# A change to a kernel

A Trainium2 kernel in raw Bass. Each change is traced through the code before it is run; then its result is given, and at the end why.

## The inputs

The reference program's inputs, by name, type and shape:

~~~text
x: float32 [64, 64, 128]
ctx_1024: float32 [64, 64, 128]
mask_Bx1x1xS2_bf1: bool [64, 1, 1, 64]
g_xattn: float32 [2]
g_ffn: float32 [2]
L0_xattn_Wq: float32 [128, 128]
L0_xattn_bq: float32 [128]
L0_xattn_Wqa: float32 [128, 16]
L0_xattn_bqa: float32 [16]
L0_xattn_Wk: float32 [128, 128]
L0_xattn_bk: float32 [128]
L0_xattn_Wka: float32 [128, 16]
L0_xattn_bka: float32 [16]
L0_xattn_Wv: float32 [128, 128]
L0_xattn_bv: float32 [128]
L0_xattn_Wt: float32 [128, 128]
L0_xattn_bt: float32 [128]
L0_xattn_Wp: float32 [128, 128]
L0_xattn_bp: float32 [128]
L0_ffn_W_router: float32 [128, 8]
L0_ffn_b_router: float32 [8]
L0_ffn_W1: float32 [8, 128, 512]
L0_ffn_b1: float32 [8, 512]
L0_ffn_W2: float32 [8, 512, 128]
L0_ffn_b2: float32 [8, 128]
L1_xattn_Wq: float32 [128, 128]
L1_xattn_Wk: float32 [128, 128]
L1_xattn_Wv: float32 [128, 128]
L1_xattn_Wo: float32 [128, 128]
L1_ffn_router_w: float32 [8, 128]
L1_ffn_w1: float32 [8, 128, 512]
L1_ffn_w2: float32 [8, 512, 128]
~~~

## The kernel

This version passes the check below. Parts that the changes do not touch are left out, as marked.

~~~python
from contextlib import ExitStack
import concourse.bass as bass
from concourse import mybir
ALU = mybir.AluOpType
ACT = mybir.ActivationFunctionType
F32 = mybir.dt.float32
F16 = mybir.dt.float16
U32 = mybir.dt.uint32
I32 = mybir.dt.int32
U8 = mybir.dt.uint8
AX = mybir.AxisListType.X
ds = bass.ds
P = 128
D = 128
SEQ = 64
NB = 64
NTOK = NB * SEQ
NT = NTOK // P
CT_TILES = 4
CHUNK = CT_TILES * P
NC = NTOK // CHUNK
NP = NC // 2
CB = CHUNK // SEQ
H, DH = 16, 8
HP = H // 2
HG = 4
E, FF, TOPK = 8, 512, 2
# ... lines 28 to 49 left out
def bc(ap, axis, n):
    shape = list(ap.shape)
    shape.insert(axis, n)
    return ap.unsqueeze(axis).broadcast_to(shape)
def build(nc, A, out):
    ctx = ExitStack()
    with ctx:
        def sb(name, shape, dt=F32):
            return ctx.enter_context(nc.sbuf_tensor(name, shape, dt))
        def sem(name):
            return ctx.enter_context(nc.semaphore(name))
# ... lines 61 to 66 left out
        XN = sb("XN", [P, NT, D])
        W = sb("W", [P, 11, D])
        wq, wqT, wk, wkT, wv, wtT, wp, wq1T, wk1T, wv1T, wo1T = (W[:, i, :] for i in range(11))
        wa = sb("wa", [P, 2, H])
# ... lines 71 to 80 left out
        ident = sb("ident", [P, P])
        ident16 = sb("ident16", [P, P], F16)
        tri16 = sb("tri16", [P, P], F16)
        ones16 = sb("ones16", [P, P], F16)
        hmask = sb("hmask", [P, H])
# ... lines 86 to 106 left out
        sel16 = sb("sel16", [P, NT, E], F16)
        cum16 = sb("cum16", [P, E], F16)
# ... lines 109 to 115 left out
        pack = sb("pack", [P, 2, CT_TILES, TOPK, ROW16], F16)
        turn = sb("turn", [1, XS_LEAD])
        zrow = sb("zrow", [P, ROW16], F16)
# ... lines 119 to 139 left out
        mask16 = sb("mask16", [NT, P], F16)
        mask_bias = sb("mask_bias", [P, NT])
        w1h = sb("w1h", [P, E * FF], F16)
        w1l = sb("w1l", [P, E * FF], F16)
# ... lines 144 to 146 left out
        def at(kb, shape, dt=F32):
            size = {F32: 4, U32: 4, F16: 2}[dt]
            n = 1
            for s in shape:
                n *= s
            a = int(kb * 256)
            assert a + n * size // 4 <= WORK // 4, (kb, shape)
            v = work[:, a:a + n * size // 4]
            if dt is not F32:
                v = v.bitcast(dt)
            names = "abcdef"[:len(shape)]
            if len(shape) > 1:
                v = v.rearrange(f"p ({' '.join(names)}) -> p {' '.join(names)}",
                                **{k: s for k, s in zip(names[1:], shape[1:])})
            return v
# ... lines 162 to 166 left out
        w2blk = at(24, [NT, 2, H])
# ... lines 168 to 170 left out
        gp = at(76, [NB, H])
# ... lines 172 to 181 left out
        kb16 = at(84, [H])
# ... lines 183 to 185 left out
        smx = at(84.75, [H])
# ... lines 187 to 190 left out
        padt = at(94, [E, 2, ROW16], F16)
        b2b = at(104, [E * D])
        xin = at(0, [XS_LEAD, 2, ROW16], F16)
        xgT = at(8.25, [2, 2, TILE], F16)
        hid = at(10.25, [2, FC, TILE])
        yrow = at(18.5, [XS_LEAD, 2, D])
        yc = at(44, [4, CT_TILES, TOPK, D])
# ... lines 198 to 215 stand in the diff
        k16 = at(28, [NC, 2, CHUNK], F16)
        pack_more = at(4, [2, CT_TILES, TOPK, ROW16], F16)
        w1raw1 = w2[:, 3 * HG * CHUNK // 2:3 * HG * CHUNK // 2 + 2 * FF].rearrange("p (u n) -> p u n", u=2)
        pexp = XN[:, NT // 2:NT, :].rearrange("p (u t) d -> p u (t d)", u=2)
        PS = ctx.enter_context(nc.psum_tensor("PS", [P, 8, 512], F32))
# ... lines 221 to 246 left out
        zero, filled = sem("zero"), sem("filled")
# ... lines 248 to 257 left out
        before = [0, rounds[0]]
# ... lines 259 to 265 left out
        ones_in = sem("ones_in")
        qk_in = [sem(f"qk_in{u}") for u in range(2)]
        qm_in = [sem(f"qm_in{u}") for u in range(2)]
# ... lines 269 to 279 stand in the diff
        y_spare = [w1h[:, u * 2 * YCOLS:(u + 1) * 2 * YCOLS].bitcast(F32) for u in range(2)]
        y_spare.append(w1l[:, 2 * YCOLS:4 * YCOLS].bitcast(F32))
        y_spare.append(XN[:, NT - YCOLS // D:NT, :].rearrange("p t d -> p (t d)"))
# ... lines 283 to 301 left out
        def tiles(c):
            return slice(c * CT_TILES, (c + 1) * CT_TILES)
        def cols(c):
            return slice(c * CHUNK, (c + 1) * CHUNK)
        def pair(p):
            return slice(2 * p * CT_TILES, (2 * p + 2) * CT_TILES)
        def group(l, p):
            return pair(p) if l == 0 or p < NP - 1 else tiles(p + NP - 1)
        def group_of(l, c):
            return c // 2 if l == 0 or c < NC - 2 else c - NP + 1
# ... lines 312 to 338 left out
        CT_BANK, CT_PREV = (2, 3, 2, 3, 3, 3, 3, 3), (None, None, 0, 1, 3, 4, 5, 6)
        V_BANK, V_PREV = (5, 4, 5, 4, 4, 5, 4, 5), (None, None, 0, 1, 3, None, 4, 5)
        DE, DEE = D + E, D + 2 * E
# ... lines 342 to 348 stand in the diff
        RANK0, TOTAL0 = 320, 384
        def attended_ps(c):
            return banks(2 * (c % 2), 1024).rearrange("p (b n) -> p b n", b=2)[:, :, 0:2 * DEE]\
# ... lines 352 to 354 left out
        def chunk_at(g, lead):
            k, rest = divmod(g - lead, CT_TILES)
            return k if rest == 0 and 0 <= k < NC else None
        GROUPS = (NP, NP + 1)
# ... lines 359 to 362 left out
        def route_at(step, g):
            return [k for k, at_ in enumerate(ROUTE[step]) if at_ == g]
        def max_stored(engine):
            for term in range(2):
                diag = nmax_dram[term].rearrange("j b n -> (j b) n")[0:HG * HG:HG + 1, :]
                engine.dma_start(diag, nmaxT[64 * term:64 * term + 64, :]).then_inc(n_out, 16)
# ... lines 369 to 376 stand in the diff
            def then(ins):
                n[0] += 1
                ins.then_inc(pool_step, 1)
                pool.wait_ge(pool_step, n[0])
            g = nc.gpsimd
            g.memset(ident[:], 0.0)
# ... lines 383 to 390 left out
            for t in (ident, ident16):
# ... lines 392 to 395 left out
            then(g.affine_select(out=hmask[:], in_=hmask[:], compare_op=ALU.is_ge, fill=0.0, base=0,
                                 pattern=[[-DH, H]], channel_multiplier=1))
            g.affine_select(out=hmask[:], in_=hmask[:], compare_op=ALU.is_ge, fill=0.0, base=DH - 1,
                            pattern=[[DH, H]], channel_multiplier=-1)
# ... lines 400 to 410 left out
            g.memset(zrow[:], 0.0).then_inc(zero, 1)
# ... lines 412 to 423 left out
            def scatter(l, c, parts=range(CT_TILES), terms=range(TOPK)):
                pool.wait_ge(pack_lo, l * NC + c + 1)
                if 1 in terms:
                    pool.wait_ge(rt[l]["packed"], c + 1)
                pool.wait_ge(rt[l]["ranked"], group_of(l, c) + 1)
                for s in parts:
                    for k in terms:
                        T = c * CT_TILES + s
                        g.indirect_dma_start(xs[l], bass.IndirectOffsetOnAxis(adr_i[:, k, T:T + 1], 0),
                                             pack_of(l, c)[:, s, k, :].bitcast(U32), None)\
                            .then_inc(scat[l][SCAT[l][c]], 16)
            def experts(l):
                def step(i, q):
                    pool.wait_ge(ff["yrow"][q % 2], (i + before[l]) * (XS_LEAD // 2) + q // 2 + 1)
                    g.tensor_tensor(turn[:, q:q + 1], lane[0:1, :], lane[0:1, :], ALU.mult).then_inc(ff["turn"][0], 1)
# ... lines 439 to 444 left out
            g.tensor_copy(X[:, :, D:DE], bc(crow_lg, 1, NT))
            for e in range(E):
                pool.wait_ge(xn_done, e + 1)
                g.tensor_tensor(X[:, tiles(e), 0:D], X[:, tiles(e), 0:D], bc(crow, 1, CT_TILES), ALU.add).then_inc(x_plus, 1)
# ... lines 449 to 452 left out
            for c in range(NC):
                for k in range(TOPK):
                    scatter(0, c, terms=(k,))
            experts(0)
            for c in range(NC):
# ... lines 458 to 476 stand in the diff
            def head_gathered(q):
                for u in range(2):
                    g.indirect_dma_start(xin[:, q, u, :].bitcast(U32), None, xs[1][0:FIX0, :],
# ... lines 480 to 499 left out
        def _(sp):
            def parts_store(which, c, parts16, s_):
                for third, part in enumerate(QK_PARTS[which]):
# ... lines 503 to 521 left out
            sp.wait_ge(zero, 1)
            sp.dma_start(nmax_dram.rearrange("t j b n -> (t j b n)").rearrange("(p m n) -> p m n", p=P, m=2),
                         bc(zrow[:, 0:D * 2], 1, 2)).then_inc(filled, 16)
# ... lines 525 to 562 left out
            sp.dma_start(q3[96:97, :, :, :].rearrange("p u r n -> p (u r n)").rearrange("p (m n) -> p m n", n=P),
                         bc(ones16[0:1, :], 1, 2 * HG * CHUNK // P)).then_inc(ones_in, 16)
            sp.dma_start(k3[96:104, :, :, :].rearrange("p u r n -> p (u r n)").rearrange("p (m n) -> p m n", n=P),
                         bc(ones16[0:8, :], 1, 3 * HG * CHUNK // P)).then_inc(ones_in, 16)
            sp.wait_ge(mask_rows, 1)
            sp.dma_start(mask_dram, mask16[:]).then_inc(mask_out, 16)
            def blocks(dst, which, c, s_):
                for j in range(HG):
                    sp.dma_start(dst[j:QK_ROWS:HG, c % 2, j, :, :], qk_dram[which][c, j:QK_ROWS:HG]).then_inc(s_, 16)
            def load(c):
# ... lines 573 to 576 left out
                if c >= 3:
                    sp.wait_ge(st_ps, CT_TILES * (c - 2))
# ... lines 579 to 582 left out
                sp.dma_start(kmask[96:97, u, :, :, :].rearrange("o j r n -> o (j r) n"),
                             row.broadcast_to([1, H, CHUNK])).then_inc(qk_in[u], 16)
            def load_blocks(c):
                sp.wait_ge(q_blank, c % 2 + 1)
                if c >= 2:
                    sp.wait_ge(st_ps, CT_TILES * (c - 1))
                blocks(qmask, 0, c, qm_in[c % 2])
            def load_max(c):
# ... lines 591 to 593 left out
                if c >= 2:
                    sp.wait_ge(st_ps, CT_TILES * (c - 1))
# ... lines 596 to 623 left out
            sp.wait_ge(st_ps, NT)
# ... lines 625 to 638 left out
        def _(pe):
            t = nc.tensor
            def mm(o, lhsT, rhs, start=True, stop=True):
                return t.matmul(o, lhsT, rhs, start=start, stop=stop, skip_group_check=True)
# ... lines 643 to 650 left out
            mm(PS[:, 5, D:D + 1], wa32[:, 0, :, :].rearrange("p j h -> p (j h)"), bcol[:, 0:1]).then_inc(fold_ps, 1)
            def q_logits(c):
# ... lines 653 to 655 left out
                mm(PS[j:j + 32, 6 + c // 4, :], wqqa, xnT[:, cols(c)]).then_inc(soft["logits"], 1)
# ... lines 657 to 689 left out
            def pool_(r, a):
# ... lines 691 to 701 left out
                mm(PS[:, 4 + a, :], w, xp[:, a * 512:(a + 1) * 512]).then_inc(soft["projected"], 1)
# ... lines 703 to 716 left out
            def values(c):
# ... lines 718 to 720 left out
                mm(PS[:, V_BANK[c], :], wv, ctT[:, cols(c)]).then_inc(v_ps, 1)
# ... lines 722 to 734 left out
            def route_rank(l, p):
# ... lines 736 to 744 left out
                mm(o, tri16[:], sel, start=False).then_inc(rt[l]["rank"], 1)
            def route_total(l):
                pe.wait_ge(rt[l]["count"], GROUPS[l])
                mm(PS[:, BANK_RANK[l], TOTAL0:TOTAL0 + E], ones16[:], cum16[:]).then_inc(rt[l]["rank"], 1)
            def key_parts(c):
# ... lines 750 to 752 left out
                mm(PS[:, BANK_K[c % 2], :], wk1T, ctT[:, cols(c)]).then_inc(qk_ps, 1)
            for step, m, n in ORDER:
# ... lines 755 to 761 left out
                elif step == "weights":
                    weights_transposed(m, n)
                elif step == "pool":
                    pool_(m, n)
                elif step == "keys":
                    keys(m)
                elif step == "key_logits":
                    key_logits(m)
                elif step == "fold":
                    (fold_transposed, fold_router)[m]()
                elif step == "choose":
                    route_rank(0, m)
                elif step == "values":
                    values(m)
                elif step == "attend":
                    attended(m)
            def experts(l):
# ... lines 779 to 783 left out
                def gather(i, q):
# ... lines 785 to 790 left out
                    o = PS[:, v, 0:TILE].bitcast(F16).rearrange("p (h u n) -> p h u n", h=2, u=2)
# ... lines 792 to 795 left out
                def up(i, q, e):
# ... lines 797 to 799 left out
                    for c in range(FC):
                        o = PF[:, (2 + 2 * v) * 512 + c * TILE:(2 + 2 * v) * 512 + (c + 1) * TILE]
                        for k, (w, h) in enumerate(((w1h, 0), (w1h, 1), (w1l, 0))):
                            ins = mm(o, w[:, ds(e * FF + c * P, P)], xgT[:, v, h, :], start=k == 0, stop=k == 2)
                    ins.then_inc(f["up"][v], 1)
                def down(i, q, e):
# ... lines 806 to 808 left out
                    for u in range(2):
                        for c in range(FC):
                            ins = mm(PS[:, 6 + v, u * D:(u + 1) * D], hid[:, v, c, u * P:(u + 1) * P],
# ... lines 812 to 815 left out
                def round_(i, first, last):
                    for q in range(XS_LEAD):
# ... lines 818 to 821 left out
                        elif not last:
# ... lines 823 to 826 left out
                        elif not first:
# ... lines 828 to 839 left out
            t.transpose(PS[:, 4, 0:NT], mask_f[:], ident[0:NT, 0:NT]).then_inc(mask_T, 1)
            def query_transposed(c):
# ... lines 842 to 844 left out
                for s in range(CT_TILES):
                    ins = t.transpose(PS[:, BANK_X3[c % 2], s * P:(s + 1) * P], XN[:, c * CT_TILES + s, :], ident[:])
                ins.then_inc(x3t_ps, 1)
            def query_projected(c):
# ... lines 849 to 851 left out
                mm(PS[:, BANK_Q[c % 2], :], wq1T, xnT1[:, c % 2, :]).then_inc(qk_ps, 1)
                for s in range(CT_TILES):
                    T = c * CT_TILES + s
                    ins = mm(PS[:, BANK_LG, T * E:(T + 1) * E], xnT1[:, c % 2, s * P:(s + 1) * P], wrc[:, 1, :])
# ... lines 856 to 862 left out
            for p in range(NP - 1):
                query(p)
            def scores(T):
# ... lines 866 to 870 left out
                for b in range(2):
                    q_ = slice(s * P + b * SEQ, s * P + (b + 1) * SEQ)
                    for r in range(HG):
                        ins = mm(PF[b * SEQ:(b + 1) * SEQ, r * 256:(r + 1) * 256], q3[0:97, c % 2, r, q_],
                                 kmask[0:97, c % 2, :, r, q_])
                ins.then_inc(s_ps, 1)
            def scores_by_key(T):
                c, s = T // CT_TILES, T % CT_TILES
                if s == 0:
                    pe.wait_ge(qm_in[c % 2], 16 * HG * (c // 2 + 1))
                    pe.wait_ge(n_in, 16 * (c + 1))
                if T >= 1:
                    pe.wait_ge(p_done, T)
                for b in range(2):
                    q_ = slice(s * P + b * SEQ, s * P + (b + 1) * SEQ)
                    for r in range(HG):
                        ins = mm(PF[b * SEQ:(b + 1) * SEQ, 1024 + r * 256:1024 + (r + 1) * 256],
                                 k3[0:104, c % 3, r, q_], qmask[0:104, c % 2, :, r, q_])
# ... lines 889 to 912 stand in the diff
                    pe.wait_ge(x3_done, T)
                mm(PS[:, 6, 0:DE], oT[:, T % 2, :], wox[:]).then_inc(o_ps, 1)
            for g in range(G0, G1):
# ... lines 916 to 928 stand in the diff
                    project_heads(g - 4)
                k = chunk_at(g, 3 - LEAD)
                if k is not None:
# ... lines 932 to 935 left out
                    t.transpose(PS[:, 7, 0:P // 2].bitcast(F16), nmax16.rearrange("p k n -> p (k n)"), ident16[:])\
                        .then_inc(nT_ps, 1)
                k = chunk_at(g, -2)
                if k is not None:
                    pe.wait_ge(nT_sb, k + 1)
                    for s in range(CT_TILES):
                        T = k * CT_TILES + s
# ... lines 943 to 949 stand in the diff
        @block.scalar
        def _(act):
            a = nc.scalar
            act.wait_ge(w_in, 16 * NW)
            a.activation(gt[:], g4[:], ACT.Tanh).then_inc(gates, 1)
            def load(c):
                act.wait_ge(xt_ps, c + 1)
                a.activation(xnT[:, cols(c)], PS[:, XT_BANK[c], :], ACT.Copy).then_inc(xt_done, 1)
                act.wait_ge(c_ps, c + 1)
                a.activation(ctT[:, cols(c)], PS[:, CT_BANK[c], :], ACT.Copy).then_inc(c_done, 1)
            def fold_copied():
                act.wait_ge(fold_ps, 2)
                a.activation(foldT.rearrange("p i d -> p (i d)"), PS[:, 4, :], ACT.Copy).then_inc(gates, 1)
            def route_high(l, c):
# ... lines 964 to 966 left out
                a.activation(pack_of(l, c)[:, :, 0, 0:D], XN[:, slots(l, c), :], ACT.Copy).then_inc(pack_hi, 1)
            def route_copy(l, c):
                act.wait_ge(pack_lo, l * NC + c + 1)
                a.activation(pack_of(l, c)[:, :, 1, 0:2 * D], pack_of(l, c)[:, :, 0, 0:2 * D], ACT.Copy).then_inc(rt[l]["packed"], 1)
            def route_exp(l, p):
                act.wait_ge(gap, l * NP + p + 1)
                a.activation(wexp[:, group(l, p)], wdif[:, group(l, p)], ACT.Exp).then_inc(gap_exp, 1)
            for step, m, n in ORDER:
                half = slice(n * 512, (n + 1) * 512)
                if step == "load":
                    load(m)
                elif step == "exp":
                    act.wait_ge(soft["shifted"], 2 * m + n + 1)
                    a.activation(se[:, half], sl[:, half], ACT.Exp, scale=float(DH) ** -0.5).then_inc(soft["exp"], 1)
                elif step == "pooled":
                    act.wait_ge(soft["pooled"], 2 * m + n + 1)
                    a.activation(xp[:, half], PS[:, 2 + n, :], ACT.Copy).then_inc(soft["pooled_sb"], 1)
                elif step == "keys":
                    act.wait_ge(gsem["ps"], m + 1)
                    act.wait_ge(consts, 2)
                    a.activation(g32[:, m * NB // 2:(m + 1) * NB // 2, 0:H], PS[:, 2 + m, :].rearrange("p (b h) -> p b h", h=H),
                                 ACT.Copy).then_inc(gsem["sb"], 1)
                elif step == "fold" and m == 0:
                    fold_copied()
                elif step == "keyparts":
                    for c in (2 * m, 2 * m + 1):
                        act.wait_ge(qk_ps, c + 1)
                        act.wait_ge(soft["head_prod"], 4)
                        a.activation(k16[:, c, 0, :], PS[:, BANK_K[c % 2], :], ACT.Copy).then_inc(qk_hi, 1)
                elif step == "choose":
# ... lines 997 to 999 left out
                elif step == "rows":
# ... lines 1001 to 1023 left out
            a.activation(mask_bias[:], PS[:, 4, 0:NT], ACT.Copy).then_inc(mask_sb, 1)
            act.wait_ge(ff["stored"][XS_LEAD - 1], STORED * rounds[0])
            def blanked(m, s_):
                a.activation(m.rearrange("p j r n -> p (j r n)").rearrange("p (m n) -> p m n", n=2 * D),
                             bc(zrow[:, 0:2 * D], 1, HG * HG * CHUNK // (2 * D)), ACT.Copy).then_inc(s_, 1)
# ... lines 1029 to 1032 left out
            for p in range(NP):
                for c in (2 * p, 2 * p + 1):
# ... lines 1035 to 1037 left out
                    a.activation(xnT1[:, c % 2, :], PS[:, BANK_X3[c % 2], :], ACT.Copy).then_inc(x3t_sb, 1)
                for c in (2 * p, 2 * p + 1):
                    act.wait_ge(qk_ps, NC + c + 1)
                    a.activation(q16[c][:, 0, :], PS[:, BANK_Q[c % 2], :], ACT.Copy, scale=QK_SCALE[0])\
                        .then_inc(qk_hi, 1)
            act.wait_ge(mask_sb, 1)
            for g in range(G0, G1):
                T = g
# ... lines 1046 to 1068 stand in the diff
                    if k >= 1:
                        act.wait_ge(n_out, 32 * k)
                    a.activation(nmaxT, PS[:, 7, 0:P // 2].bitcast(F16), ACT.Copy).then_inc(nT_sb, 1)
# ... lines 1072 to 1075 left out
                k = chunk_at(g, -2)
                if k is not None:
                    act.wait_ge(v9_ps, k + 1)
                    act.wait_ge(blank, 1)
                    if k >= 2:
# ... lines 1081 to 1087 stand in the diff
                        act.wait_ge(q_blank, 1)
                        act.wait_ge(n_out, 32)
                        max_loaded(act, 0)
# ... lines 1091 to 1101 left out
        def _(dve):
            n = [0]
            v_ = nc.vector
            def link(ins):
                n[0] += 1
                ins.then_inc(dve_step, 1)
                dve.wait_ge(dve_step, n[0])
            def tt(o, x, y, op):
                return v_.tensor_tensor(o, x, y, op)
            def norm_scale(t):
# ... lines 1112 to 1121 left out
                link(v_.tensor_scalar(y.bitcast(I32), z.bitcast(I32), -1.0, float(0x5F3759DF), ALU.mult, ALU.add))
                for _ in range(3):
                    link(v_.scalar_tensor_tensor(out=z, in0=y, scalar=-0.5, in1=y, op0=ALU.mult, op1=ALU.mult))
                    link(tt(z, z, x, ALU.mult))
                    link(v_.scalar_tensor_tensor(out=y, in0=z, scalar=1.5, in1=y, op0=ALU.add, op1=ALU.mult))
            def norm_rows(t, slot, done):
                for s in range(t.stop - t.start):
                    T = t.start + s
                    ins = v_.tensor_scalar(XN[:, slot + s, :], X[:, T, 0:D], mv[:, T, 0:1], rstd[:, T:T + 1],
                                           ALU.subtract, ALU.mult)
                    if s % CT_TILES == CT_TILES - 1:
                        ins.then_inc(done, 1)
            def norm(t, slot, done):
                norm_scale(t)
                tt(std[:, t], nwt[:, 0, 0:t.stop - t.start], rstd[:, t], ALU.mult)
                norm_rows(t, slot, done)
            def split_w1(l, raw, e):
                dve.wait_ge(w1_in[l][e % 2], 16 * (e // 2 + 1))
                o = slice(e * FF, (e + 1) * FF)
                link(v_.tensor_scalar(w1h[:, o], raw[:, e % 2, :], WSCALE, None, ALU.mult))
                v_.scalar_tensor_tensor(out=w1l[:, o], in0=raw[:, e % 2, :], scalar=WSCALE, in1=w1h[:, o],
                                        op0=ALU.mult, op1=ALU.subtract).then_inc(w1_lo[l], 1)
            def load(c):
# ... lines 1145 to 1149 left out
                if c == 0:
                    dve.wait_ge(w_in, 16 * NW)
                    dve.wait_ge(consts, 1)
                    v_.tensor_copy(wa32[:, :, :, 0:H], bc(wa[:], 2, 4)).then_inc(fold_in, 1)
                    v_.tensor_scalar(centre, ident[:], 1 / D, None, ALU.subtract)
# ... lines 1155 to 1157 left out
                    v_.tensor_copy(wqqa[:, 0:H], PS[:, 4, 0:H])
                    v_.tensor_scalar(wtp[:, 0:D], PS[:, 4, D:2 * D], gt[:, 0:1], None, ALU.mult)
                    v_.tensor_scalar(wqp[:, 0:D], PS[:, 4, 2 * D:3 * D], gt[:, 0:1], None, ALU.mult)
                    v_.tensor_copy(wrc[:].rearrange("p l e -> p (l e)"), PS[:, 5, 2 * D:2 * D + 2 * E])
                    v_.tensor_scalar(wka_bk, wa32[:, 1, 0, :], bcol[:, 1:2], None, ALU.mult)
                    link(tt(crow, PS[:, 5, 0:D], bpb[:], ALU.add))
                    v_.tensor_scalar(crow, crow, gt[:, 0:1], None, ALU.mult)
# ... lines 1165 to 1174 left out
            def shift(r, a):
                half = slice(a * 512, (a + 1) * 512)
                g3 = sl[:, half].rearrange("p (g l) -> p g l", l=SEQ)
# ... lines 1178 to 1182 left out
                else:
                    dve.wait_ge(soft["logits"], NC + a + 1)
                    link(tt(g3, PS[:, 6 + a, :].rearrange("p (g l) -> p g l", l=SEQ),
                            bc(kb16[:, a * CB:(a + 1) * CB], 2, SEQ), ALU.add))
                link(v_.tensor_reduce(mx, g3, AX, ALU.max))
                tt(g3, g3, bc(mx, 2, SEQ), ALU.subtract).then_inc(soft["shifted"], 1)
            def weights(r, a):
                e3 = se[:, a * 512:(a + 1) * 512].rearrange("p (g l) -> p g l", l=SEQ)
                g_ = slice(a * CB, (a + 1) * CB)
                dve.wait_ge(soft["exp"], 2 * r + a + 1)
                link(v_.tensor_reduce(ssum[:, g_], e3, AX, ALU.add))
                link(v_.reciprocal(srec[:, g_], ssum[:, g_]))
                tt(e3, e3, bc(srec[:, g_], 2, SEQ), ALU.mult).then_inc(soft["weights"], 1)
            def weight_blocks(r, a):
                dve.wait_ge(soft["wT"], 2 * r + a + 1)
                dve.wait_ge(consts, 2)
                for hb in range(2):
                    ph = slice(hb * 64, hb * 64 + 64)
                    o = w2blk.rearrange("p (a j s) b h -> p a s j b h", a=2, j=4)[ph, a, :, :, hb, :]
                    i_ = PS[ph, a, :].rearrange("p (s j h) -> p s j h", s=4, j=4)[:, :, :, 0:H]
                    ins = v_.tensor_copy(o, i_)
                ins.then_inc(soft["blocks"], 1)
            def heads(r, a):
                dst, bias = ((pq, bcol[:, 0:1]), (pkv, bcol[:, 1:2]))[r]
                b_ = slice(a * NB // 2, (a + 1) * NB // 2)
                dve.wait_ge(soft["projected"], 2 * r + a + 1)
                p3 = prod.rearrange("p (b h) -> p b h", h=H)[:, b_, :]
                link(tt(p3, PS[:, 4 + a, :].rearrange("p (b h) -> p b h", h=H), bc(hmask[:], 1, NB // 2), ALU.mult))
# ... lines 1211 to 1213 left out
                if r == 0:
                    tt(gp[:, b_, :], bc(wa[:, 1, :], 1, NB // 2), bc(pq[:, b_], 2, H), ALU.mult).then_inc(gsem["moving"], 1)
# ... lines 1216 to 1218 left out
            def scaled_values(c):
# ... lines 1220 to 1222 left out
                v_.scalar_tensor_tensor(out=uT[:, c % 2, :].rearrange("p (b l) -> p b l", l=SEQ),
                                        in0=PS[:, V_BANK[c], :].rearrange("p (b l) -> p b l", l=SEQ),
                                        scalar=bcol[:, 2:3], in1=bc(pkv[:, c * CB:(c + 1) * CB], 2, SEQ),
                                        op0=ALU.add, op1=ALU.mult).then_inc(u_done, 1)
# ... lines 1227 to 1244 left out
            def route_choose(l, p):
# ... lines 1246 to 1256 left out
                tt(wdif[:, t], rmax[:, 2, t], rmax[:, 0, t], ALU.subtract).then_inc(gap, 1)
# ... lines 1258 to 1262 left out
            def route_rows(l, p):
# ... lines 1264 to 1266 left out
                tt(a_, PS[:, BANK_RANK[l], RANK0:RANK0 + width(t) * E].rearrange("p (s e) -> p s e", e=E),
                   bc(expert_row[:], 1, width(t)), ALU.add).then_inc(rt[l]["rank_read"], 1)
# ... lines 1269 to 1281 left out
            def route_weights(l, p):
                t = group(l, p)
                dve.wait_ge(gap_exp, l * NP + p + 1)
# ... lines 1285 to 1289 left out
            def route_table(l):
# ... lines 1291 to 1305 left out
                def count(B, at_, o_er, o_row, m):
# ... lines 1307 to 1309 left out
                    if o_row is not None:
                        link(tt(B, B, bc(jump[:], 1, m), ALU.mult))
# ... lines 1312 to 1317 left out
                else:
# ... lines 1319 to 1322 left out
                    link(v_.tensor_scalar(alt, er, float(P), float(FIX0), ALU.mult, ALU.add))
                    link(tt(alt, alt, row, ALU.subtract))
                    link(tt(alt, alt, er2, ALU.mult))
# ... lines 1326 to 1336 left out
            for step, m, a in ORDER:
                if step == "load":
                    load(m)
                elif step == "logits":
                    shift(m, a)
                elif step == "weights":
                    weights(m, a)
                elif step == "pool":
                    weight_blocks(m, a)
                elif step == "heads":
                    heads(m, a)
                elif step == "keys":
                    key_bias(m)
                elif step == "split":
                    split_w1(0, w1raw, m)
                elif step == "fold" and m == 1:
                    fold_logits()
                elif step == "table":
                    route_table(0)
                elif step == "route":
                    norm_scale(pair(m))
                elif step == "keyparts":
                    for c in (2 * m, 2 * m + 1):
                        dve.wait_ge(qk_hi, c + 1)
                        tt(k16[:, c, 1, :], PS[:, BANK_K[c % 2], :], k16[:, c, 0, :], ALU.subtract)\
                            .then_inc(qk_lo, 1)
                elif step == "choose":
# ... lines 1364 to 1366 left out
                elif step == "rows":
# ... lines 1368 to 1371 left out
                elif step == "scale":
                    scaled_values(m)
                elif step == "add":
                    residual(m)
            def parts_of_projection(c):
                dve.wait_ge(qk_hi, NC + c + 1)
                v_.scalar_tensor_tensor(out=q16[c][:, 1, :], in0=PS[:, BANK_Q[c % 2], :],
                                        scalar=QK_SCALE[0], in1=q16[c][:, 0, :],
                                        op0=ALU.mult, op1=ALU.subtract).then_inc(qk_lo, 1)
            def experts(l):
                f, i0 = ff, before[l]
                def parts(i, q):
# ... lines 1384 to 1386 left out
                    v_.tensor_copy(xgT[:, v, :, :].rearrange("p h n -> p (h n)"), PS[:, v, 0:TILE].bitcast(F16))\
                        .then_inc(f["xT_sb"][v], 1)
                def result(i, q):
# ... lines 1390 to 1395 left out
                    if l == 0:
                        e = dve.value_load(eidx_i[0:1, l, ds(i * XS_LEAD + q, 1)], min_val=0, max_val=E - 1)
                        tt(yrow[:, q, :, :], y, bc(b2b[:, ds(e * D, D)], 1, 2), ALU.add).then_inc(f["biased"][0], 1)
                        dve.wait_ge(f["biased"][0], i * XS_LEAD + q + 1)
                        y = yrow[:, q, :, :]
                    for u in range(2):
                        w = xin[:, q, u, :].bitcast(F32)[:, D + 1:D + 2]
                        ins = v_.tensor_scalar(yrow[:, q, u, :], y[:, u, :], w, None, ALU.mult)
                    ins.then_inc(f["yrow"][v], 1)
                def round_(i, first, last):
                    for q in range(XS_LEAD):
                        if q < XS_LEAD - 1:
                            parts(i, q + 1)
                        elif not last:
# ... lines 1410 to 1412 left out
                        elif not first:
# ... lines 1414 to 1436 left out
            link(v_.tensor_copy(mask_f[:], mask_u8[:]))
            v_.tensor_scalar(mask16[:], mask_f[:], -1.0, -MASKED, ALU.add, ALU.mult)
            link(v_.tensor_scalar(mask_f[:], mask_f[:], -1.0, None, ALU.add))
# ... lines 1440 to 1449 stand in the diff
                    combine(0, c)
                dve.wait_ge(x_ff[0], 2 * p + 2)
                norm(pair(p), pair(p).start, xn3)
# ... lines 1453 to 1455 left out
            for g in range(G0, G1):
                k = g + LEAD - 1
                if k in (0, 1):
                    parts_of_projection(NC - 2 + k)
# ... lines 1460 to 1493 stand in the diff
                    dve.wait_ge(s_ps, T + 1)
                    v_.tensor_reduce(rmaxq[:, c % 2, s, :], banks(0, 1024).rearrange("p (h k) -> p h k", h=H),
                                     AX, ALU.max).then_inc(s_max, 1)
                    if s == CT_TILES - 1:
# ... lines 1498 to 1500 left out
                        link(v_.tensor_scalar(nmax.rearrange("p (j r s) -> p s r j", j=HG, r=HG),
                                              rmaxq[:, c % 2, :, :].rearrange("p s (r j) -> p s r j", r=HG),
                                              -1.0, None, ALU.mult))
                        link(v_.tensor_copy(nmax16[:, 0, :], nmax))
                        tt(nmax16[:, 1, :], nmax, nmax16[:, 0, :], ALU.subtract).then_inc(n_ready, 1)
# ... lines 1506 to 1518 left out
                k = chunk_at(g, 3)
# ... lines 1520 to 1522 left out
                if k is not None:
# ... lines 1524 to 1528 left out
_OUT = ((NB, SEQ, D), "float32")
def kernel(**inputs):
# ... lines 1531 to 1534 left out
    col = lambda a: a.reshape(D, 1)
    def by_group(a):
        z = np.zeros((4, 32), a.dtype)
        z[:, :H] = a
# ... lines 1539 to 1545 stand in the diff
        "g": np.concatenate([v["g_xattn"], v["g_ffn"]]).reshape(1, 4),
        "W": np.stack([v["L0_xattn_Wq"], v["L0_xattn_Wq"].T, v["L0_xattn_Wk"], v["L0_xattn_Wk"].T, v["L0_xattn_Wv"],
                       v["L0_xattn_Wt"].T, v["L0_xattn_Wp"], by_lane(v["L1_xattn_Wq"].T), by_lane(v["L1_xattn_Wk"].T),
                       v["L1_xattn_Wv"].T, wo]),
# ... lines 1550 to 1553 left out
        "bp": v["L0_xattn_bp"].reshape(1, D), "br": v["L0_ffn_b_router"].reshape(1, E),
        "b1": v["L0_ffn_b1"].reshape(E, FC, P).transpose(2, 0, 1).reshape(P, E * FC),
        "b2": v["L0_ffn_b2"].reshape(1, E * D),
# ... lines 1557 to 1567 left out
    return r.results[0]["out"].reshape(_OUT[0])
~~~

## The check

Each version is built for the chip and then run in the instruction-level simulator with its race detector on. The run must end, and the outputs must be finite and agree with the reference within bounds. A version can fail by a data race, a semaphore race, a deadlock, NaN or inf, wrong values, a read of memory that it has not written, or a refusal by the build. The simulator fills memory that was never written with NaN and refuses most reads of bytes that still belong to an earlier tile.

## Change 1, to the kernel above

~~~diff
--- before.py
+++ after.py
@@ -198,18 +198,17 @@
         fixs = at(104, [7, ROW16], F16)
         qmask = at(0, [2, HG, HG, CHUNK], F16)
         kmask = at(77.5, [2, HG, HG, CHUNK], F16)
-        p16 = at(40, [2, 2, 1024], F16)
+        oTs = at(44, [2, 4 * SEQ])
         q3 = at(32, [2, HG, CHUNK], F16)
         k3 = w2[:, 0:3 * HG * CHUNK // 2].bitcast(F16).rearrange("p (u r n) -> p u r n", u=3, r=HG)
         rmaxq = at(48, [2, CT_TILES, H])
         nmax = at(48.5, [CT_TILES * H])
         nmax16 = at(48.75, [2, CT_TILES * H], F16)
         nmaxT = at(49, [P], F16)
-        orec = at(49.25, [32])
-        onorm = at(49.5, [2, HP * 2 * DH])
+        orec = at(49.25, [H])
+        onorm = at(49.5, [H * DH])
         oT = at(50.5, [2, P])
-        v9h = at(68, [2, CT_TILES, H, 2, DH + 1], F16)
-        v9l = at(72.5, [2, CT_TILES, H, 2, DH + 1], F16)
+        v9 = at(68, [2, CT_TILES, H, 2, DH + 1])
         xnT1 = at(40, [2, CHUNK])
         q16 = [w[:, 2 * s * CHUNK:2 * (s + 1) * CHUNK].rearrange("p (h n) -> p h n", h=2)
                for w, s in ((w1l, 0), (w1l, 1), (w1h, 0), (w1h, 1), (w1h, 2), (w1h, 3), (w1l, 2), (w1l, 3))]
@@ -269,11 +268,11 @@
         q_blank, k_blank = sem("q_blank"), sem("k_blank")
         n_out = sem("n_out")
         n_in = sem("n_in")
-        v9_ps, v9_sb, v9_lo = sem("v9_ps"), sem("v9_sb"), sem("v9_lo")
+        v9_ps, v9_sb = sem("v9_ps"), sem("v9_sb")
         s_ps, s_max = sem("s_ps"), sem("s_max")
         n_ready, nT_ps, nT_sb = sem("n_ready"), sem("nT_ps"), sem("nT_sb")
-        st_ps, p_done, p_hi, p_lo, p_lo_last = (sem(k) for k in ("st_ps", "p_done", "p_hi", "p_lo", "p_lo_last"))
-        av_ps, o_norm = sem("av_ps"), sem("o_norm")
+        st_ps, p_done = sem("st_ps"), sem("p_done")
+        av_ps, av_sb, head_ps, o_norm = (sem(k) for k in ("av_ps", "av_sb", "head_ps", "o_norm"))
         oT_ps, oT_sb, o_ps, x3_done = sem("oT_ps"), sem("oT_sb"), sem("o_ps"), sem("x3_done")
         stored = sem("stored")
         YC = (6, 4)
@@ -342,7 +341,6 @@
         PART_STORES = 3 * 16
         QK_LOADS = 3 + HG
         LEAD = 6
-        LAST_LO = 5
         G0, G1 = -LEAD - 2, NT + 10
         BANK_RANK = (6, 7)
         BANK_Q, BANK_K, BANK_X3, BANK_LG = (2, 5), (4, 5), (3, 4), 6
@@ -369,8 +367,8 @@
         def max_loaded(engine, c):
             engine.dma_start(qmask[96:104, c % 2, :, :, :].rearrange("p j r n -> p j (r n)"),
                              nmax_dram.rearrange("t j b n -> (t j) b n")).then_inc(n_in, 16)
-        def low_part(T):
-            return (p_lo, T + 1) if T < NT - LAST_LO else (p_lo_last, T + 1 - NT + LAST_LO)
+        VB = 2 * (DH + 1)
+        WEIGHTED_PS, TURNED_PS, HEADS_PS = PS[:, 4, 0:HG * SEQ], PS[:, 4, 2 * P:3 * P], PS[:, 5, 0:H * (DH + 1)]
         @block.gpsimd
         def _(pool):
             n = [0]
@@ -458,19 +456,13 @@
                 rows, s_, value = y_slot(0, c)
                 pool.wait_ge(s_, value)
                 g.tensor_tensor(rows[:, :, 0, :], rows[:, :, 0, :], rows[:, :, 1, :], ALU.add).then_inc(y_sum, 1)
-            for step in range(NT + 16):
-                if step < NT - LAST_LO:
-                    pool.wait_ge(p_hi, step + 1)
-                    if step >= 2:
-                        pool.wait_ge(av_ps, step - 1)
-                    g.tensor_tensor(p16[:, step % 2, 1, :], pexp[:, step % 2, :], p16[:, step % 2, 0, :],
-                                    ALU.subtract).then_inc(p_lo, 1)
-                p_, rest = divmod(step - 16, 2 * CT_TILES)
-                if 0 <= p_ < NP - 2:
-                    scatter(1, 2 * p_ + rest // CT_TILES, (rest % CT_TILES,))
-                elif NP - 2 <= p_ < NP and rest % CT_TILES == 0:
+            for c in range(NC):
+                if c < NC // 2:
+                    for s in range(CT_TILES):
+                        scatter(1, c, (s,))
+                else:
                     for k in range(TOPK):
-                        scatter(1, 2 * p_ + rest // CT_TILES, terms=(k,))
+                        scatter(1, c, terms=(k,))
             pool.wait_ge(table, 2)
             for u in range(2):
                 pool.wait_ge(*scattered(1, u))
@@ -889,24 +881,34 @@
                 ins.then_inc(st_ps, 1)
             def weigh(T):
                 c, s = T // CT_TILES, T % CT_TILES
-                pe.wait_ge(*low_part(T))
+                pe.wait_ge(p_done, T + 1)
                 if s == 0:
-                    pe.wait_ge(v9_lo, c + 1)
+                    pe.wait_ge(v9_sb, c + 1)
+                if T >= 1:
+                    pe.wait_ge(av_sb, T)
+                if T >= 3:
+                    pe.wait_ge(oT_sb, T - 2)
+                for r in range(HG):
+                    for j in range(HG):
+                        h = r * HG + j
+                        ins = mm(WEIGHTED_PS[32 * j:32 * j + VB, r * SEQ:(r + 1) * SEQ],
+                                 v9[:, c % 2, s, h, :, :].rearrange("p b n -> p (b n)"),
+                                 pexp[:, T % 2, h * SEQ:(h + 1) * SEQ])
+                ins.then_inc(av_ps, 1)
+            def heads_by_query(T):
+                pe.wait_ge(av_sb, T + 1)
                 if T >= 1:
                     pe.wait_ge(o_norm, T)
-                for hp in range(HP):
-                    for k, (h, v) in enumerate(((0, v9h), (0, v9l), (1, v9h))):
-                        ins = mm(PS[:, 4, hp * 36:(hp + 1) * 36], p16[:, T % 2, h, hp * P:(hp + 1) * P],
-                                 v[:, c % 2, s, 2 * hp:2 * hp + 2, :, :].rearrange("p h b n -> p (h b n)"),
-                                 start=k == 0, stop=k == 2)
-                ins.then_inc(av_ps, 1)
+                for r in range(HG):
+                    for b in range(2):
+                        o = HEADS_PS[b * SEQ:(b + 1) * SEQ, r * HG * (DH + 1):(r + 1) * HG * (DH + 1)]
+                        ins = mm(o.rearrange("p (j n) -> p j n", j=HG), oTs[:, T % 2, r * SEQ:(r + 1) * SEQ],
+                                 ident[:].rearrange("p (j n) -> p j n", j=HG)[:, :, b * (DH + 1):(b + 1) * (DH + 1)])
+                ins.then_inc(head_ps, 1)
             def heads_transposed(T):
                 pe.wait_ge(o_norm, T + 1)
-                if T >= 1:
-                    pe.wait_ge(oT_sb, T)
-                for b in range(2):
-                    ins = t.transpose(PS[:, 5, b * P:(b + 1) * P], onorm[:, b, :], ident[:])
-                ins.then_inc(oT_ps, 1)
+                pe.wait_ge(av_sb, min(T + 3, NT))
+                t.transpose(TURNED_PS, onorm, ident[:]).then_inc(oT_ps, 1)
             def project_heads(T):
                 pe.wait_ge(oT_sb, T + 1)
                 if T >= 1:
@@ -916,13 +918,17 @@
                 if 0 <= g < NT:
                     if g == 0:
                         pe.wait_ge(qk_lo, 2 * NC)
+                        pe.wait_ge(zero, 1)
+                        mm(WEIGHTED_PS, zrow[:, 0:P], zrow[:, 0:HG * SEQ])
                     scores_by_key(g)
                 if 0 <= g + LEAD < NT:
                     scores(g + LEAD)
                 if g == -LEAD:
                     query(NP - 1)
+                if 0 <= g - 1 < NT:
+                    weigh(g - 1)
                 if 0 <= g - 2 < NT:
-                    weigh(g - 2)
+                    heads_by_query(g - 2)
                 if 0 <= g - 3 < NT:
                     heads_transposed(g - 3)
                 if 0 <= g - 4 < NT:
@@ -943,7 +949,7 @@
                         ins = mm(PS[:, 7, s * D:(s + 1) * D], ctT[:, T * P:(T + 1) * P], wv1T)
                     ins.then_inc(v9_ps, 1)
                 for k in route_at("rank", g):
-                    pe.wait_ge(v9_lo, min(2 * k + 5, NC))
+                    pe.wait_ge(v9_sb, min(2 * k + 5, NC))
                     route_rank(1, k)
             route_total(1)
             experts(1)
@@ -1046,23 +1052,20 @@
                 if 0 <= T < NT:
                     act.wait_ge(st_ps, T + 1)
                     if T >= 2:
-                        act.wait_ge(*low_part(T - 2))
+                        act.wait_ge(av_ps, T - 1)
                     a.activation(pexp[:, T % 2, :], banks(2, 1024), ACT.Exp, bias=mask_bias[:, T:T + 1]).then_inc(p_done, 1)
-                    act.wait_ge(p_done, T + 1)
+                T = g - 1
+                if 0 <= T < NT:
+                    act.wait_ge(av_ps, T + 1)
                     if T >= 2:
-                        act.wait_ge(av_ps, T - 1)
-                    a.activation(p16[:, T % 2, 0, :], pexp[:, T % 2, :], ACT.Copy).then_inc(p_hi, 1)
+                        act.wait_ge(head_ps, T - 1)
+                    a.activation(oTs[:, T % 2, :], WEIGHTED_PS, ACT.Copy).then_inc(av_sb, 1)
                 T = g - 3
                 if 0 <= T < NT:
                     act.wait_ge(oT_ps, T + 1)
                     if T >= 2:
                         act.wait_ge(o_ps, T - 1)
-                    for h2 in range(2):
-                        ph = slice(h2 * 64, h2 * 64 + 64)
-                        ins = a.activation(oT[ph, T % 2, :].rearrange("p (b q) -> p b q", b=2),
-                                           PS[ph, 5, 0:2 * P].rearrange("p (b h q) -> p b h q", b=2, h=2)[:, :, h2, :],
-                                           ACT.Copy)
-                    ins.then_inc(oT_sb, 1)
+                    a.activation(oT[:, T % 2, :], TURNED_PS, ACT.Copy).then_inc(oT_sb, 1)
                 k = chunk_at(g, 3 - LEAD)
                 if k is not None:
                     act.wait_ge(nT_ps, k + 1)
@@ -1081,7 +1084,7 @@
                         act.wait_ge(av_ps, CT_TILES * (k - 1))
                     for hb in range(2):
                         ph = slice(hb * 64, hb * 64 + 64)
-                        ins = a.activation(v9h[ph, k % 2, :, :, hb, 0:DH].rearrange("p s h d -> p (s h) d"),
+                        ins = a.activation(v9[ph, k % 2, :, :, hb, 0:DH].rearrange("p s h d -> p (s h) d"),
                                            PS[ph, 7, :].rearrange("p (n d) -> p n d", d=DH), ACT.Copy)
                     ins.then_inc(v9_sb, 1)
                     if k == 0:
@@ -1440,10 +1443,9 @@
             v_.tensor_scalar(mask_f[:], mask_f[:], BIG, None, ALU.mult).then_inc(mask_rows, 1)
             v_.tensor_scalar(wox[:], wox[:], gt[:, 1:2], None, ALU.mult)
             link(v_.memset(cum16[:], 0.0))
-            v_.memset(v9l, 0.0)
-            link(v_.memset(v9h, 0.0))
+            link(v_.memset(v9, 0.0))
             for hb in range(2):
-                ins = v_.memset(v9h[hb * 64:hb * 64 + 64, :, :, :, hb, DH:DH + 1].rearrange("p u s h n -> p (u s h) n"), 1.0)
+                ins = v_.memset(v9[hb * 64:hb * 64 + 64, :, :, :, hb, DH:DH + 1].rearrange("p u s h n -> p (u s h) n"), 1.0)
             ins.then_inc(blank, 1)
             for p in range(NP):
                 for c in (2 * p, 2 * p + 1):
@@ -1460,34 +1462,18 @@
                 if k == 2:
                     dve.wait_ge(xnT1_read, NC)
                     tt(X[:, :, D:DE], PS[:, BANK_LG, 0:NT * E].rearrange("p (t e) -> p t e", e=E), bc(std[:], 2, E), ALU.mult)
-                k = chunk_at(g, -1)
-                if k is not None:
-                    dve.wait_ge(v9_sb, k + 1)
-                    for hb in range(2):
-                        ph = slice(hb * 64, hb * 64 + 64)
-                        v9 = [v[ph, k % 2, :, :, hb, 0:DH].rearrange("p s h d -> p (s h) d") for v in (v9h, v9l)]
-                        ins = tt(v9[1], PS[ph, 7, :].rearrange("p (n d) -> p n d", d=DH), v9[0], ALU.subtract)
-                    ins.then_inc(v9_lo, 1)
                 T = g - 5
                 if 0 <= T < NT:
                     dve.wait_ge(o_ps, T + 1)
                     tt(X[:, T, :], X[:, T, :], PS[:, 6, 0:DE], ALU.add).then_inc(x3_done, 1)
                 T = g - 3
                 if 0 <= T < NT:
-                    o = PS[:, 4, 0:HP * 36].rearrange("p (m h b n) -> p m h b n", m=HP, h=2, b=2)
-                    rec = orec.rearrange("p (m h b) -> p b m h", b=2, m=HP)
-                    dve.wait_ge(av_ps, T + 1)
-                    link(v_.reciprocal(orec, PS[:, 4, 0:HP * 36].rearrange("p (k n) -> p k n", n=DH + 1)[:, :, DH]))
+                    o = HEADS_PS.rearrange("p (h n) -> p h n", n=DH + 1)
+                    dve.wait_ge(head_ps, T + 1)
+                    link(v_.reciprocal(orec, o[:, :, DH]))
                     if T >= 1:
                         dve.wait_ge(oT_ps, T)
-                    for b in range(2):
-                        ins = tt(onorm[:, b, :].rearrange("p (h m d) -> p m h d", h=2, m=HP), o[:, :, :, b, 0:DH],
-                                 bc(rec[:, b, :, :], 3, DH), ALU.mult)
-                    ins.then_inc(o_norm, 1)
-                T = g - 1
-                if NT - LAST_LO <= T < NT:
-                    dve.wait_ge(p_hi, T + 1)
-                    tt(p16[:, T % 2, 1, :], pexp[:, T % 2, :], p16[:, T % 2, 0, :], ALU.subtract).then_inc(p_lo_last, 1)
+                    tt(onorm.rearrange("p (h d) -> p h d", d=DH), o[:, :, 0:DH], bc(orec, 2, DH), ALU.mult).then_inc(o_norm, 1)
                 T = g + LEAD
                 if 0 <= T < NT:
                     c, s = T // CT_TILES, T % CT_TILES
@@ -1539,7 +1525,7 @@
         return z.reshape(P, 1)
     def by_lane(w):
         return w.reshape(D, HG, HG, DH).transpose(0, 1, 3, 2).reshape(D, D)
-    wo = v["L1_xattn_Wo"].T.reshape(HP, 2, DH, D).transpose(1, 0, 2, 3).reshape(D, D)
+    wo = v["L1_xattn_Wo"].T
     arrays = {
         "x": v["x"].reshape(NTOK, D), "ctx": v["ctx_1024"].reshape(NTOK, D),
         "mask": v["mask_Bx1x1xS2_bf1"].reshape(NT, P).view(np.uint8),
~~~

### Trace

**Step 1. Hunks in order.**
- Buffers: `p16` goes; `oTs` (44 KB, 2 KB) is added. `orec` is 16 words, `onorm` 128 words. One fp32 `v9` at 68 replaces `v9h`/`v9l`.
- Semaphores: `v9_lo, p_hi, p_lo, p_lo_last` go; `av_sb, head_ps` come. `LAST_LO` goes.
- `low_part` goes. `WEIGHTED_PS` is bank 4 columns 0:256, `TURNED_PS` is bank 4 columns 256:384, `HEADS_PS` is bank 5 columns 0:144.
- Pool: the low-part loop goes and plain scatter loops remain.
- PE: `weigh` is rewritten, `heads_by_query` is new, `heads_transposed` makes one transpose into bank 4. `weigh` moves to `g - 1`, and a zeroing matmul is added. The rank wait uses `v9_sb`.
- ACT: `pexp` waits on `av_ps`; a new copy writes `oTs`; the `oT` copy reads `TURNED_PS`.
- DVE: `v9` memsets, no low parts, normalisation from `HEADS_PS`.
- Host: `wo` is plain `Wo.T`.

**Step 2. Space and names.** `oTs` covers 44 to 46 KB. `xnT1` ends at 44 and `rmaxq` starts at 48. `v9` is 2·4·16·2·9 = 2304 words, 9216 bytes, 68 to 77, below `kmask` at 77.5. `onorm` ends at 50, below `oT` at 50.5. `yc` shares 44 upward, as it already shared with `p16`. The printed regions fit.

**Step 3. Are the new matmuls legal and correct?** For `weigh`, the stationary slice is 128 by 18 and moving `pexp` is 128 by 64, both fp32. Output is 18 partitions at 32j, j = 0..3, so starts are 0, 32, 64, 96. `heads_by_query` reads `oTs` as K=128, M=64, and identity columns 32j+9b+n. It therefore yields row 32j+9b+n transposed to column (4r+j)·9+n, for block b at partitions 64b. Head h = 4r+j matches `v9[..., h, ...]` and `pexp[:, h*SEQ...]`. `onorm` is then in natural head order, which agrees with the unpermuted `Wo.T`. The values hold.

**Step 4. Are partitions 18..31 of each quadrant defined?** ACT copies all 128 rows of `WEIGHTED_PS`. The line `mm(WEIGHTED_PS, zrow[:, 0:P], zrow[:, 0:HG*SEQ])` first writes zeros to all 128 rows, after `zero`. `zrow` has at least 256 columns, because `zrow[:, 0:D * 2]` is already read. Later `start` matmuls clear bits, not data, as the Trainium skill's PSUM page says, so neither the zeros nor `TURNED_PS` data is lost. No uninitialised rows reach the identity product.

**Step 5. Bank 4 and 5 before g = 0.** Bank 4 earlier holds key parts, the mask transpose and X3; bank 5 holds query projections. `pe.wait_ge(qk_lo, 2 * NC)` follows DVE's last read of projections, which follows the ACT copies feeding them. ACT reads the mask before its loop. Closed.

**Step 6. `v9` hand-over.** ACT waits `blank` before writing values over the memset. From chunk 2 it waits `av_ps >= 4(k-1)`, so `weigh` has finished chunk k-2. PE waits `v9_sb >= c+1`. Bank 7 now has only the ACT reader, so `v9_sb` replaces `v9_lo` correctly.

**Step 7. Slots of `pexp` and `oTs`.** `pexp(T)` waits `av_ps >= T-1`, so `weigh(T-2)` is complete. The copy into `oTs` for T waits `head_ps >= T-1`, so the heads of T-2 are complete. `weigh(T)` waits `av_sb >= T`, and `heads_by_query(T)` waits `o_norm >= T`, which covers DVE's read of bank 5. All four match.

**Step 8. Does the loop deadlock?** At g = 10, PE's `weigh(9)` needs `p_done` 10, `av_sb` 9 and `oT_sb` 7. `heads_by_query(8)` needs `av_sb` 9 and `o_norm` 8. `heads_transposed(7)` needs `o_norm` 8 and `av_sb` 10. ACT at g = 10 copies weighted 9 once `av_ps` is 10 and `head_ps` is 8, then copies `oT` 7 after `oT_ps` 8. DVE at g = 10 normalises 7 after `head_ps` 8 and `oT_ps` 7. Each comes from an earlier issue; no cycle shows among printed waits.

**Step 9. Who protects `TURNED_PS` against its ACT reader?** The removed wait was `pe.wait_ge(oT_sb, T)` inside `heads_transposed`. Now `heads_transposed(T)` at g = T+3 depends on `weigh(T+2)` just before it, which waits `oT_sb >= T`. So for T = 10, `weigh(12)` waits `oT_sb >= 10`: transpose 9 has been copied. The wait `av_sb >= T+3` also keeps ACT off `WEIGHTED_PS` in the same bank. The middle trips close.

**Step 10. The last trips, NT = 32.** `weigh` runs only for `g - 1 < 32`, so its last call is `weigh(31)` at g = 32, waiting `oT_sb >= 29`. The same trip issues `heads_transposed(29)`.
At g = 33 there is no `weigh`. `heads_by_query(31)` waits `av_sb >= 32` and `o_norm >= 31`. `heads_transposed(30)` waits `o_norm >= 31` and `av_sb >= min(33, 32) = 32`. It overwrites `TURNED_PS`, so it needs `oT_sb >= 30`.
Does `av_sb` 32 imply that? ACT at g = 32 performs the weighted copy 31 first and the `oT` copy 29 after it. It does not.
Does `o_norm` 31 imply it? DVE's normalisation of 30 waits `head_ps >= 31` and `oT_ps >= 30`; the latter says transpose 29 was written, not copied. DVE's `o_ps >= 29` in that trip reaches back only to `project_heads(28)`, with `oT_sb >= 29`.
`project_heads(29)` does wait `oT_sb >= 30`, but PE issues it after `heads_transposed(30)`.

**Step 11. The next trip.** At g = 34, `heads_transposed(31)` needs `oT_sb >= 31`. The preceding `project_heads(29)` gives only 30, and `av_sb` is already saturated at 32. `o_norm` 32 again follows `oT_ps` 31 alone. The gap is there twice.

**Step 12. Is there distance in time?** After `oT_ps` 30, ACT's copy and DVE's 128-element multiply both start; the transpose follows the multiply. The two paths are of similar length, so nothing keeps them safely apart. The PSUM page also makes a PE write beside an ACT read in one bank and quadrant a collision. Route steps in left-out lines might add an edge through DVE or ACT; no printed line does.

**Step 13. Pool and the rest.** The scatter keeps its own waits on `pack_lo`, `packed` and `ranked`; the lost `p_hi` pacing cannot be judged where lines are left out. The onorm overwrite waits `oT_ps`, and `oT` slots wait `o_ps`.

**Step 14. Weighing.** Arithmetic, space, initialisation and progress hold. The fault is the tail: `min(T + 3, NT)` saturates while `weigh`'s `oT_sb` wait has ended, leaving PE's transposes 30 and 31 unordered with ACT's reads of 29 and 30. The forecast is a data race on bank 4, the remaining doubt being an unseen route wait.

Verdict before the run: it fails with a data race (chance of passing: 24 in 100).

### Result

The version failed with a data race.

~~~text
PsumBankConflict: PSUM bank conflict (core 0): PE WRITE(PS) and the earlier Activation READ(PS) both use PSUM bank 4, partitions 0-31, and nothing orders them: the earlier instruction is Activation instruction #370 and engine PE is only synchronized with Activation instructions through #369.
Prior Instruction I-11289 : ACT Activation wait:S[o_ps]>=28 out=[dt.float32@work_set+13056:[[28032, 128], [1, 128]]] in=[dt.float32@PS_set+2304:[[4096, 128], [1, 128]], 0, 1, 0] func=ActivationFunctionType.Copy  update:S[oT_sb]++1
Current Instruction I-7427 :  PE Matmult wait:S[av_sb]>=32 out=[dt.float32@PS_set+2304:[[4096, 128], [1, 128]]] in=[dt.float32@ident_set:[[128, 128], [1, 128]], dt.float32@work_set+12672:[[28032, 128], [1, 128]]] start_tensor_calc=True stop_tensor_calc=True is_transpose=True tile_size=(128, 128) tile_position=(0, 0)  update:S[oT_ps]++1
~~~

## Trying a fix

Step 10 found this. The Activation read, `wait:S[o_ps]>=28` updating `oT_sb`, is copy 29; the PE write, `wait:S[av_sb]>=32`, is transpose 30. PE's synchronization ends at #369, before #370. `heads_transposed` needs its own `oT_sb >= T`, which also closes Step 11's transpose 31.

~~~diff
--- before.py
+++ after.py
@@ -909,4 +909,6 @@
                 pe.wait_ge(o_norm, T + 1)
                 pe.wait_ge(av_sb, min(T + 3, NT))
+                if T >= 1:
+                    pe.wait_ge(oT_sb, T)
                 t.transpose(TURNED_PS, onorm, ident[:]).then_inc(oT_ps, 1)
             def project_heads(T):
~~~

Transposes 30 and 31 now wait for 30 and 31 finished copies, so bank 4 is free. Copy T - 1 needs `oT_ps >= T` and `o_ps >= T - 2`, both issued by PE before the new wait, so no cycle appears among printed lines. The next increment of `oT_sb` needs the transpose behind that wait, and no space is added. The remaining risk is a later race in left-out routing or expert lines that the stopped run never reached. Chance of passing: 72 in 100.

The patched version passed the check.

The run confirms that the patch cures the fault and that the loop ends with right values; the patched version was not run on a chip. No run tested transpose 31's wait alone. In earlier trips `av_sb` already implies the new wait, since ACT makes copy T - 1 before weighted copy T + 2. The patch gives up only the unsafe overlap at the tail.

## Why change 1 failed

The deciding rule is the checker's bank rule: a PE write and an ACT read of one bank and partition group must be ordered. The Trainium skill's PSUM page gives the hardware side: such an overlap raises `PSUM_COLLISION` and spoils reads. Before the change, `heads_transposed` itself waited for `oT_sb`, then guarding bank 5. Here the columns are also identical, so a chip is exposed too (not run).

The trace in hindsight. The forecast before the first run was right, and step 10 decided it.

Step 6 is false where it says "Bank 7 now has only the ACT reader". `BANK_RANK = (6, 7)` and `route_rows` reads `PS[:, BANK_RANK[l], ...]` on DVE, so bank 7 has a DVE reader for l = 1. Its conclusion on `v9_sb` stands.

Step 11's second gap, transpose 31, is not named by the message; the patched version closes it with `oT_sb` 31. Step 12's similar lengths are a guess. Its doubt about an unseen edge is settled by the message. Step 13's pacing rested on left-out lines; in the simulator the patched version passes.

To carry over. When a reuse guard is moved from a buffer's writer to another stage of a software pipeline, run the drain trips: the stage that carries the wait may have ended, and a `min(..., NT)` count saturates there.
